# Graph edge sums, a three-layer softplus MLP, residual and layer norm

A Trainium2 kernel in raw Bass, and a series of changes to it. Each change is traced through the code, then its result is given.

The edge phase walks 1612 tiles of up to 128 edges in groups of up to eight: the scalar and vector engines split each feature tile into three bf16 parts, the tensor engine sums rows of equal node id, and Pool scatters the sums with accumulating DMAs into four zeroed DRAM tables. When `table_settled` shows that all scatters have landed, the sync engine loads the tables in 13 chunks into four `tab` slots that reuse `rows` and `feat`. Pool adds the four tables in pairs into `half`, the tensor engine transposes and sums the two halves and runs three linear layers, the scalar engine supplies the exponential and logarithm of the softplus and the first guess of the reciprocal deviation, and the vector engine completes both and does the residual and the statistics. Pool then normalises `xn` tile by tile and the sync engine stores it. Every order between engines is an explicit semaphore count.

## The reference

~~~python
import numpy as np
import jax
import jax.numpy as jnp
def _softmax(x, axis=-1):
    return jax.nn.softmax(x, axis=axis)
def _gelu(x):
    return jax.nn.gelu(x, approximate=True)
def _silu(x):
    return jax.nn.silu(x)
def _sigmoid(x):
    return jax.nn.sigmoid(x)
def _layernorm(x, axis=-1, eps=1e-05):
    m = jnp.mean(x, axis=axis, keepdims=True)
    v = jnp.var(x, axis=axis, keepdims=True)
    return (x - m) / jnp.sqrt(v + eps)
def _scatter_add(tgt, idx, src, axis=0):
    return tgt.at[idx].add(src)
def _segment_sum(src, seg, n):
    return jax.ops.segment_sum(src, seg, n)
kernel_name = 'mk_gnn_resnorm_d1_gnn_r8_99b27d'
def setup_inputs(seed: int=0):
    np.random.seed(seed)
    _w = jnp.asarray
    def _rec_inputs():
        import jax
        import jax.numpy as jnp
        _gk = jax.random.key(seed)
        x = -0.0003713 + 1 * jax.random.normal(jax.random.fold_in(_gk, 1), (6250, 128), jnp.float32)
        _s = jax.random.randint(jax.random.fold_in(_gk, 2), (100000,), 0, 6250, jnp.int32)
        _d = jax.random.randint(jax.random.fold_in(_gk, 3), (100000,), 0, 6250, jnp.int32)
        _loop = jnp.arange(6250, dtype=jnp.int32)
        src = jnp.concatenate([_s, _d, _loop])
        dst = jnp.concatenate([_d, _s, _loop])
        _o = jnp.argsort(dst, stable=True)
        src = src[_o]
        dst = dst[_o]
        edge_attr_128 = 5.93493e-05 + 1.00006 * jax.random.normal(jax.random.fold_in(_gk, 11), (206250, 128), jnp.float32)
        return (x, src, dst, edge_attr_128)
    x, src, dst, edge_attr_128 = _rec_inputs()
    def _L0_gnn_setup():
        import jax, jax.numpy as jnp
        import numpy as np
        N_NODES = 12500
        N_EDGES = 75000
        HIDDEN = 128
        key = jax.random.key(seed)
        ks = jax.random.split(key, 12)
        s = 0.05
        x = jax.random.normal(ks[0], (N_NODES, HIDDEN), dtype=jnp.float32)
        edge_index = jax.random.randint(ks[1], (2, N_EDGES), 0, N_NODES, dtype=jnp.int64)
        edge_features = jax.random.normal(ks[2], (N_EDGES, HIDDEN), dtype=jnp.float32)
        global_feat = jax.random.normal(ks[3], (1, HIDDEN), dtype=jnp.float32)
        W_c = jax.random.normal(ks[4], (3 * HIDDEN, HIDDEN), dtype=jnp.float32) * s
        b_c = jnp.zeros((HIDDEN,), dtype=jnp.float32)
        W1 = jax.random.normal(ks[5], (HIDDEN, HIDDEN), dtype=jnp.float32) * s
        b1 = jnp.zeros((HIDDEN,), dtype=jnp.float32)
        W2 = jax.random.normal(ks[6], (HIDDEN, HIDDEN), dtype=jnp.float32) * s
        b2 = jnp.zeros((HIDDEN,), dtype=jnp.float32)
        W3 = jax.random.normal(ks[7], (HIDDEN, HIDDEN), dtype=jnp.float32) * s
        b3 = jnp.zeros((HIDDEN,), dtype=jnp.float32)
        return {'x': x, 'edge_index': edge_index, 'edge_features': edge_features, 'global_feat': global_feat, 'W_c': W_c, 'b_c': b_c, 'W1': W1, 'b1': b1, 'W2': W2, 'b2': b2, 'W3': W3, 'b3': b3}
    _L0_gnn_all = _L0_gnn_setup()
    _L0_gnn_in = {k: v for k, v in _L0_gnn_all.items() if k in ('global_feat', 'W_c', 'b_c', 'W1', 'b1', 'W2', 'b2', 'W3', 'b3')}
    del _L0_gnn_all
    return {'x': x, 'src': src, 'dst': dst, 'edge_attr_128': edge_attr_128, 'L0_gnn_global_feat': _L0_gnn_in['global_feat'], 'L0_gnn_W_c': _L0_gnn_in['W_c'], 'L0_gnn_b_c': _L0_gnn_in['b_c'], 'L0_gnn_W1': _L0_gnn_in['W1'], 'L0_gnn_b1': _L0_gnn_in['b1'], 'L0_gnn_W2': _L0_gnn_in['W2'], 'L0_gnn_b2': _L0_gnn_in['b2'], 'L0_gnn_W3': _L0_gnn_in['W3'], 'L0_gnn_b3': _L0_gnn_in['b3']}
def reference(x, src, dst, edge_attr_128, L0_gnn_global_feat, L0_gnn_W_c, L0_gnn_b_c, L0_gnn_W1, L0_gnn_b1, L0_gnn_W2, L0_gnn_b2, L0_gnn_W3, L0_gnn_b3):
    import jax
    import jax.numpy as jnp
    def _L0_gnn_ref(x, edge_index, edge_features, global_feat, W_c, b_c, W1, b1, W2, b2, W3, b3):
        import jax, jax.numpy as jnp
        import numpy as np
        N_NODES = 12500
        N_EDGES = 75000
        HIDDEN = 128
        n = x.shape[0]
        row = edge_index[0]
        edge_aggr = jnp.zeros((n, HIDDEN), dtype=x.dtype).at[row].add(edge_features)
        reps = n // global_feat.shape[0]
        global_expand = jnp.repeat(global_feat, reps, axis=0)
        combined = jnp.concatenate([x, edge_aggr, global_expand], axis=-1) @ W_c + b_c
        h = jax.nn.softplus(combined @ W1 + b1)
        h = jax.nn.softplus(h @ W2 + b2)
        return h @ W3 + b3
    edge_index = jnp.stack([src, dst])
    x = _layernorm(x + _L0_gnn_ref(x, edge_index, edge_attr_128, L0_gnn_global_feat, L0_gnn_W_c, L0_gnn_b_c, L0_gnn_W1, L0_gnn_b1, L0_gnn_W2, L0_gnn_b2, L0_gnn_W3, L0_gnn_b3), axis=-1)
    return x
_drawn_inputs = setup_inputs
def setup_inputs(seed=0):
    import zlib
    import numpy as np
    out = dict(_drawn_inputs(seed))
    spreads = {'L0_gnn_b_c': (0.0, 0.8),
     'L0_gnn_b1': (0.0, 0.8),
     'L0_gnn_b2': (0.0, 0.303),
     'L0_gnn_b3': (0.0, 0.1)}
    factors = {}
    for name, (base, spread) in spreads.items():
        noise = np.random.default_rng([zlib.crc32(name.encode()), seed]).standard_normal(out[name].shape)
        drawn = base * np.exp(spread * noise) if base else spread * noise
        out[name] = jnp.asarray(drawn.astype(out[name].dtype))
    for name, factor in factors.items():
        out[name] = (out[name] * factor).astype(out[name].dtype)
    return out
~~~

## The kernel

This version passes the check below.

~~~python
import concourse.bass as bass
from concourse import mybir
from contextlib import ExitStack
def gnn_edge_sum_mlp_layernorm(nc, x, xT, src, feats, glob, W_c, b_c, W1, b1, W2, b2, W3, b3, out):
    fp32, bf16, i32 = mybir.dt.float32, mybir.dt.bfloat16, mybir.dt.int32
    ALU = mybir.AluOpType
    ACT = mybir.ActivationFunctionType
    P = 128
    N, D = x.shape
    E = src.shape[0]
    COLS = E // P
    REST = E - COLS * P
    TILES = COLS + 1
    QUAD = 4
    GROUP = 8
    QG = GROUP // QUAD
    SLOTS = 4
    BODIES = TILES // (SLOTS * GROUP)
    LEFT = TILES - BODIES * SLOTS * GROUP
    TAIL = [min(GROUP, LEFT - t) // QUAD for t in range(0, LEFT, GROUP)]
    PADDED = (BODIES * SLOTS + len(TAIL)) * GROUP
    TABLES = 4
    ORDER = [0, 0, 0, 0, 1, 0, 1, 0, 1, 2, 0, 1, 2, 0, 1, 2, 3, 1, 2, 3, 1, 2, 3, 2, 3, 1, 3, 2, 3, 2, 3, 3]
    NP_ = 125
    NT = N // NP_
    ROWS = P * NT
    assert NP_ * NT == N and ROWS >= N + P and LEFT % QUAD == 0 and QG == 2 and len(TAIL) == 2
    assert len(ORDER) == SLOTS * GROUP and all(ORDER.count(k) == len(ORDER) // TABLES for k in range(TABLES))
    EPS = 1e-5
    feats_v = feats[0:COLS * P, :].rearrange("(p t) f -> p (t f)", t=COLS)
    src_v = src[0:COLS * P].rearrange("(p t) -> p t", t=COLS)
    tables = [nc.dram_tensor(f"node_table{k}", (ROWS, D), fp32, kind="Internal").ap() for k in range(TABLES)]
    tables_v = [t.rearrange("(p t) f -> p (t f)", t=NT) for t in tables]
    x_v = x.rearrange("(p t) f -> p (t f)", t=NT)
    out_v = out.rearrange("(p t) f -> p (t f)", t=NT)
    ctx = ExitStack()
    with ctx:
        def sb(name, shape, dt=fp32):
            return ctx.enter_context(nc.sbuf_tensor(name, shape, dt))
        def sem(name):
            return ctx.enter_context(nc.semaphore(name))
        ids_i = sb("ids_i", [P, PADDED], i32)
        code_i = sb("code_i", [P, PADDED], mybir.dt.uint16)
        code16 = code_i[:, :].bitcast(mybir.dt.float16)
        code_f = sb("code_f", [P, PADDED])
        to_spare = sb("to_spare", [P, PADDED])
        code_now = sb("code_now", [P, SLOTS, GROUP], mybir.dt.float16)
        feat = sb("feat", [P, SLOTS, GROUP * D])
        parts = sb("parts", [P, 2, 3, GROUP * D], bf16)
        rest = sb("rest", [P, 2, GROUP * D])
        same = sb("same", [P, 2, QUAD * P], bf16)
        rows = sb("rows", [P, SLOTS, GROUP * D])
        moved = sb("moved", [P, SLOTS, GROUP])
        index = sb("index", [P, SLOTS, GROUP], i32)
        zeros = sb("zeros", [P, 10 * D])
        ident = sb("ident", [P, P])
        ident16 = sb("ident16", [P, P], mybir.dt.float16)
        spare_i = sb("spare_i", [P, 1], i32)
        spare_f = sb("spare_f", [P, 1])
        power_i = sb("power_i", [P, 1], i32)
        power = power_i[:, :].bitcast(fp32)
        power16 = sb("power16", [P, 1], bf16)
        limit = sb("limit", [P, 1])
        wc = sb("wc", [P, 3, D])
        w1 = sb("w1", [P, D])
        w2 = sb("w2", [P, D])
        w3 = sb("w3", [P, D])
        wcT = sb("wcT", [P, 2, D])
        wxa = sb("wxa", [P, 2, D])
        col_glob = sb("col_glob", [P, 1])
        col_bc = sb("col_bc", [P, 1])
        col_b1 = sb("col_b1", [P, 1])
        col_b2 = sb("col_b2", [P, 1])
        const_c = sb("const_c", [P, 1])
        const_1 = sb("const_1", [P, 1])
        b3row = sb("b3row", [1, D])
        b3all = sb("b3all", [P, D])
        ones = sb("ones", [1, P])
        eps = sb("eps", [P, 1])
        xn = sb("xn", [NP_, NT * D])
        xt = sb("xt", [P, NT * NP_])
        CH = 4
        chunks = [(c, min(CH, NT - c)) for c in range(0, NT, CH)]
        NCH = len(chunks)
        aggT = sb("aggT", [P, 2, CH * NP_])
        act_a = sb("act_a", [P, 2, 2, CH * NP_])
        act_z = sb("act_z", [P, 2, 2, CH * NP_])
        act_h = sb("act_h", [P, 2, 2, CH * NP_])
        stats = sb("stats", [P, 2, CH, 6])
        mv = sb("mv", [P, 2, CH, 2])
        var = sb("var", [P, 2, CH])
        logv = sb("logv", [P, 2, CH])
        guess = sb("guess", [P, 2, CH])
        newt = sb("newt", [P, 2, 3, CH])
        TSLOTS = 4
        assert 2 * TABLES * CH * D == SLOTS * GROUP * D and 4 * CH * D == 2 * GROUP * D
        tab = [buf[:, 2 * h:2 * h + 2, :].rearrange("p a (k n) -> p (a k) n", k=2)
               for buf in (rows, feat) for h in range(2)]
        half = rest[:, :, :].rearrange("p s (h n) -> p s h n", h=2)
        ps = ctx.enter_context(nc.psum_tensor("ps", [P, 8, 512], fp32))
        SPREAD, SUMS, COUNTS = 0, 2, 4
        TURN, LIN1, LIN2, LIN3 = 0, 2, 4, 6
        zeros_set = sem("zeros_set")
        ones_set = sem("ones_set")
        pads_set = sem("pads_set")
        consts_a = sem("consts_a")
        consts_set = sem("consts_set")
        spare_set = sem("spare_set")
        ident_cast = sem("ident_cast")
        ids_loaded = sem("ids_loaded")
        codes_made = sem("codes_made")
        codes_read = sem("codes_read")
        codes_staged = sem("codes_staged")
        spare_made = sem("spare_made")
        top_ready = sem("top_ready")
        rest_ready = sem("rest_ready")
        mid_ready = sem("mid_ready")
        low_ready = sem("low_ready")
        rest_zeroed = sem("rest_zeroed")
        ids_spread = sem("ids_spread")
        same_ready = sem("same_ready")
        summed = sem("summed")
        rows_ready = sem("rows_ready")
        moved_ready = sem("moved_ready")
        index_ready = sem("index_ready")
        weights_loaded = sem("weights_loaded")
        x_loaded = sem("x_loaded")
        turned_w = sem("turned_w")
        turned_w_copied = sem("turned_w_copied")
        const_c_done = sem("const_c_done")
        const_c_ready = sem("const_c_ready")
        folded = sem("folded")
        folded_ready = sem("folded_ready")
        const_1_done = sem("const_1_done")
        const_1_ready = sem("const_1_ready")
        b3_spread = sem("b3_spread")
        b3_ready = sem("b3_ready")
        xb_ready = sem("xb_ready")
        half_ready = sem("half_ready")
        shift_ready = sem("shift_ready")
        turned = sem("turned")
        aggT_ready = sem("aggT_ready")
        lin3_done = sem("lin3_done")
        resid_done = sem("resid_done")
        stats_done = sem("stats_done")
        aggr_done = sem("aggr_done")
        var_ready = sem("var_ready")
        logv_done = sem("logv_done")
        guess_ready = sem("guess_ready")
        newt_a = sem("newt_a")
        newt_b = sem("newt_b")
        newt_c = sem("newt_c")
        rstd_ready = sem("rstd_ready")
        normed = sem("normed")
        out_sent = sem("out_sent")
        feats_loaded = [sem(f"feats_loaded{s}") for s in range(SLOTS)]
        part_zeroed = [sem(f"part_zeroed{n}") for n in range(2)]
        table_settled = [sem(f"table_settled{k}") for k in range(TABLES)]
        tab_loaded = [sem(f"tab_loaded{s}") for s in range(TSLOTS)]
        lin_done = [sem(f"lin{n}_done") for n in (1, 2)]
        abs_done = [sem(f"abs{n}_done") for n in (1, 2)]
        exp_done = [sem(f"exp{n}_done") for n in (1, 2)]
        log_done = [sem(f"log{n}_done") for n in (1, 2)]
        hidden = [sem(f"hidden{n}_ready") for n in (1, 2)]
        def wait(eng, s, value):
            if not isinstance(value, int) or value > 0:
                eng.wait_ge(s, value)
        def over_groups(eng, do):
            for i in range(2):
                for s in range(SLOTS):
                    do(i, s, QG)
            with eng.Fori(2, BODIES) as i:
                for s in range(SLOTS):
                    do(i, s, QG)
            for s, quads in enumerate(TAIL):
                do(BODIES, s, quads)
        def groups(i, s, per=1):
            return i * (SLOTS * per) + s * per
        def is_last(i, s):
            return isinstance(i, int) and (i, s) == (BODIES, len(TAIL) - 1)
        def scatters(k, i, t):
            if isinstance(i, int) and i == 0:
                return ORDER[:t].count(k)
            return i * (SLOTS * GROUP // TABLES) + (t + TABLES - 1 - k) // TABLES
        def scattered_before(eng, i, s):
            if isinstance(i, int) and i == 0:
                return
            for k in range(TABLES):
                if isinstance(i, int) and i == 1:
                    wait(eng, table_settled[k], ORDER[:(s + 1) * GROUP].count(k) * 16)
                else:
                    eng.wait_ge(table_settled[k], groups(i, s + 1 - SLOTS, GROUP // TABLES * 16))
        ZC = 10
        WRITES = NT // ZC
        def zeroed(eng, n):
            eng.wait_ge(part_zeroed[n % 2], (n // 2 + 1) * 16)
        block = ctx.enter_context(nc.Block())
        @block.sync
        def _(sp):
            sp.dma_start(ids_i[:, 0:COLS], src_v).then_inc(ids_loaded, 16)
            sp.wait_ge(pads_set, 1)
            sp.dma_start(ids_i[0:REST, COLS:TILES], src[COLS * P:E].rearrange("(p t) -> p t", t=1))\
              .then_inc(ids_loaded, 16)
            def load(i, s):
                sp.dma_start(feat[:, s, :], feats_v[:, bass.ds(groups(i, s, GROUP * D), GROUP * D)])\
                  .then_inc(feats_loaded[s], 16)
            def load_x(t):
                sp.dma_start(xn[:, bass.ds(t * D, D)], x_v[:, bass.ds(t * D, D)]).then_inc(x_loaded, 16)
                sp.dma_start(xt[:, bass.ds(t * NP_, NP_)], xT[:, bass.ds(t * NP_, NP_)]).then_inc(x_loaded, 16)
            load(0, 0)
            load(0, 1)
            sp.wait_ge(zeros_set, 1)
            for n in range(TABLES * WRITES):
                k, j = divmod(n, WRITES)
                if n >= 2:
                    zeroed(sp, n - 2)
                sp.dma_start(tables_v[k][:, j * ZC * D:(j + 1) * ZC * D], zeros[:, :])\
                  .then_inc(part_zeroed[n % 2], 16)
                if n in (0, 2):
                    load(0, 2 + n // 2)
            load_x(0)
            assert BODIES == NT
            with sp.Fori(1, BODIES) as i:
                load_x(i)
                for s in range(SLOTS):
                    sp.wait_ge(rest_ready, groups(i, s + 1 - SLOTS))
                    load(i, s)
            for s, quads in enumerate(TAIL):
                sp.wait_ge(rest_ready, groups(BODIES, s + 1 - SLOTS))
                if not is_last(BODIES, s):
                    load(BODIES, s)
            n = (TAIL[-1] * QUAD - 1) * D
            at = groups(BODIES, s, GROUP * D)
            sp.dma_start(feat[:, s, 0:n], feats_v[:, at:at + n]).then_inc(feats_loaded[s], 16)
            sp.wait_ge(rest_zeroed, 1)
            sp.dma_start(feat[0:REST, s, n:n + D], feats[COLS * P:E, :]).then_inc(feats_loaded[s], 16)
            for k in range(TABLES):
                sp.wait_ge(table_settled[k], TILES // TABLES * 16)
            def store(c):
                t0, nt = chunks[c]
                sp.wait_ge(normed, t0 + nt)
                for a, b in ((0, 112), (112, NP_)):
                    sp.dma_start(out_v[a:b, t0 * D:(t0 + nt) * D], xn[a:b, t0 * D:(t0 + nt) * D])\
                      .then_inc(out_sent, 16)
            for c, (t0, nt) in enumerate(chunks):
                wait(sp, half_ready, 2 * (c + 1 - TSLOTS))
                for k in range(TABLES):
                    sp.dma_start(tab[c % TSLOTS][:, k, 0:nt * D], tables_v[k][:, t0 * D:(t0 + nt) * D])\
                      .then_inc(tab_loaded[c % TSLOTS], 16)
                if c >= 6:
                    store(c - 6)
            for c in range(NCH - 6, NCH):
                store(c)
            sp.wait_ge(out_sent, 32 * NCH)
        @block.gpsimd
        def _(pool):
            pool.iota(ids_i[:, COLS:PADDED], [[0, PADDED - COLS]], base=N, channel_multiplier=1)\
                .then_inc(pads_set, 1)
            pool.iota(spare_i[:, :], [[0, 1]], base=N, channel_multiplier=1).then_inc(consts_a, 1)
            pool.iota(power_i[:, :], [[0, 1]], base=(127 + 60) << 23, channel_multiplier=-(1 << 23))\
                .then_inc(consts_a, 1)
            pool.memset(ident[:, :], 0.0).then_inc(consts_a, 1)
            pool.wait_ge(consts_a, 3)
            pool.affine_select(out=ident[:, :], in_=ident[:, :], compare_op=ALU.not_equal, fill=1.0, base=0,
                               pattern=[[-1, P]], channel_multiplier=1).then_inc(consts_set, 1)
            def scatter(i, s, quads):
                pool.wait_ge(index_ready, groups(i, s + 1))
                for q in range(quads):
                    pool.wait_ge(rows_ready, groups(i, s, QG) + (q + 1))
                    for t in range(q * QUAD, (q + 1) * QUAD):
                        n = s * GROUP + t
                        first = isinstance(i, int) and i == 0
                        k = ORDER[n] if first else n % TABLES
                        if first and ORDER.index(k) == n:
                            zeroed(pool, (k + 1) * WRITES - 2)
                            zeroed(pool, (k + 1) * WRITES - 1)
                        wait(pool, table_settled[k], scatters(k, i, n) * 16)
                        if not isinstance(i, int):
                            pool.nop(nofuse=True)
                        pool.indirect_dma_start(
                            tables[k], bass.IndirectOffsetOnAxis(ap=index[:, s, t:t + 1], axis=0),
                            rows[:, s, t * D:(t + 1) * D], None, compute_op=ALU.add)\
                            .then_inc(table_settled[k], 16)
            over_groups(pool, scatter)
            def add_tables(c):
                nt = chunks[c][1]
                pool.wait_ge(tab_loaded[c % TSLOTS], 16 * TABLES * (c // TSLOTS + 1))
                wait(pool, turned, c - 1)
                for h in range(2):
                    pool.tensor_tensor(half[:, c % 2, h, 0:nt * D], tab[c % TSLOTS][:, 2 * h, 0:nt * D],
                                       tab[c % TSLOTS][:, 2 * h + 1, 0:nt * D], ALU.add).then_inc(half_ready, 1)
            def normalise(c):
                t0, nt = chunks[c]
                pool.wait_ge(shift_ready, c + 1)
                for t in range(nt):
                    part = xn[:, (t0 + t) * D:(t0 + t + 1) * D]
                    pool.tensor_scalar(part, part, newt[0:NP_, c % 2, 2, t:t + 1], newt[0:NP_, c % 2, 1, t:t + 1],
                                       ALU.mult, ALU.add).then_inc(normed, 1)
            for step in range(NCH + 4):
                if step < NCH:
                    add_tables(step)
                if step >= 4:
                    normalise(step - 4)
        @block.vector
        def _(dve):
            dve.memset(zeros[:, :], 0.0).then_inc(zeros_set, 1)
            dve.memset(ones[:, :], 1.0).then_inc(ones_set, 1)
            dve.memset(eps[:, :], EPS).then_inc(ones_set, 1)
            dve.wait_ge(consts_a, 3)
            dve.tensor_copy(spare_f[:, :], spare_i[:, :]).then_inc(spare_set, 1)
            dve.tensor_scalar(limit[:, :], power, 2.5, None, ALU.mult).then_inc(spare_set, 1)
            dve.wait_ge(consts_set, 1)
            dve.tensor_copy(ident16[:, :], ident[:, :]).then_inc(ident_cast, 1)
            dve.tensor_copy(power16[:, :], power).then_inc(ident_cast, 1)
            dve.wait_ge(ids_loaded, 32)
            dve.tensor_scalar(code_i[:, :], ids_i[:, :], 1024.0, None, ALU.add).then_inc(codes_made, 1)
            def stage(i, s):
                dve.tensor_copy(code_now[:, s % SLOTS, :], code16[:, bass.ds(groups(i, s, GROUP), GROUP)])\
                   .then_inc(codes_staged, 1)
            dve.wait_ge(codes_made, 1)
            stage(0, 0)
            stage(0, 1)
            dve.tensor_copy(code_f[:, :], code16).then_inc(codes_read, 1)
            dve.wait_ge(spare_set, 2)
            dve.tensor_scalar(to_spare[:, :], ids_i[:, :], -1.0, spare_f[:, :], ALU.mult, ALU.add)\
               .then_inc(spare_made, 1)
            dve.wait_ge(codes_read, 1)
            dve.wait_ge(spare_made, 1)
            def split_rest(i, s, n):
                dve.wait_ge(top_ready, groups(i, s + 1))
                dve.tensor_tensor(rest[:, s % 2, 0:n], feat[:, s % SLOTS, 0:n], parts[:, s % 2, 0, 0:n],
                                  ALU.subtract).then_inc(rest_ready, 1)
            def split_low(i, s, n):
                dve.wait_ge(mid_ready, groups(i, s + 1))
                dve.tensor_tensor(parts[:, s % 2, 2, 0:n], rest[:, s % 2, 0:n], parts[:, s % 2, 1, 0:n],
                                  ALU.subtract).then_inc(low_ready, 1)
            def compare(i, s, q):
                dve.wait_ge(ids_spread, groups(i, s, QG) + (q + 1))
                dve.tensor_tensor(
                    same[:, q, :].rearrange("p (t e) -> p t e", t=QUAD),
                    ps[:, SPREAD + q, :].rearrange("p (t e) -> p t e", t=QUAD),
                    code_f[:, bass.ds(groups(i, s, GROUP) + q * QUAD, QUAD)].unsqueeze(2).to_broadcast([P, QUAD, P]),
                    ALU.is_equal).then_inc(same_ready, 1)
            def number(i, s, quads):
                n = quads * QUAD
                at = bass.ds(groups(i, s, GROUP), n)
                dve.wait_ge(summed, groups(i, s, QG) + quads)
                dve.scalar_tensor_tensor(moved[:, s, 0:n], ps[:, COUNTS, s * GROUP:s * GROUP + n], limit[:, :],
                                         to_spare[:, at], ALU.is_ge, ALU.mult).then_inc(moved_ready, 1)
                scattered_before(dve, i, s)
                dve.wait_ge(moved_ready, groups(i, s + 1))
                dve.tensor_tensor(index[:, s, 0:n], moved[:, s, 0:n], ids_i[:, at], ALU.add)\
                   .then_inc(index_ready, 1)
            def mark(i, s, quads):
                tail = isinstance(i, int) and i == BODIES
                n = (TAIL[s + 1] * QUAD if tail and s + 1 < len(TAIL) else GROUP) * D
                if tail and s == 0:
                    end = TAIL[-1] * QUAD * D
                    dve.memset(feat[:, len(TAIL) - 1, end - D:end], 0.0).then_inc(rest_zeroed, 1)
                compare(i, s, 0)
                if not tail:
                    stage(i, s + 2)
                if not is_last(i, s):
                    split_rest(i, s + 1, n)
                if quads > 1:
                    compare(i, s, 1)
                if not is_last(i, s):
                    split_low(i, s + 1, n)
                number(i, s, quads)
            split_rest(0, 0, GROUP * D)
            split_low(0, 0, GROUP * D)
            over_groups(dve, mark)
            dve.wait_ge(x_loaded, 32 * NT)
            dve.wait_ge(b3_ready, 1)
            x3 = xn[:, :].rearrange("p (t f) -> p t f", f=D)
            dve.tensor_tensor(x3, x3, b3all[0:NP_, :].unsqueeze(1).to_broadcast([NP_, NT, D]), ALU.add)\
               .then_inc(xb_ready, 1)
            def copy_sums(c):
                n = chunks[c][1] * NP_
                dve.wait_ge(turned, c + 1)
                wait(dve, lin_done[0], c - 1)
                dve.tensor_copy(aggT[:, c % 2, 0:n], ps[:, TURN + c % 2, 0:n]).then_inc(aggT_ready, 1)
            def softplus(layer, c):
                n = chunks[c][1] * NP_
                dve.wait_ge(log_done[layer], c + 1)
                dve.scalar_tensor_tensor(act_h[:, layer, c % 2, 0:n], act_z[:, layer, c % 2, 0:n], 0.0,
                                         act_a[:, layer, c % 2, 0:n], ALU.max, ALU.add).then_inc(hidden[layer], 1)
            def residual(c):
                t0, nt = chunks[c]
                part = xn[:, t0 * D:(t0 + nt) * D]
                dve.wait_ge(lin3_done, c + 1)
                if c == 0:
                    dve.wait_ge(xb_ready, 1)
                dve.tensor_tensor(part, part, ps[0:NP_, LIN3 + c % 2, 0:nt * D], ALU.add).then_inc(resid_done, 1)
            def statistics(c):
                t0, nt = chunks[c]
                dve.wait_ge(resid_done, c + 1)
                for t in range(nt):
                    dve.bn_stats(stats[0:NP_, c % 2, t, :], xn[:, (t0 + t) * D:(t0 + t + 1) * D])\
                       .then_inc(stats_done, 1)
                for t in range(nt):
                    dve.wait_ge(stats_done, t0 + t + 1)
                    dve.bn_aggr(mv[0:NP_, c % 2, t, :], stats[0:NP_, c % 2, t, :]).then_inc(aggr_done, 1)
                dve.wait_ge(aggr_done, t0 + nt)
                dve.tensor_scalar(var[0:NP_, c % 2, 0:nt], mv[0:NP_, c % 2, 0:nt, 1], EPS, None, ALU.add)\
                   .then_inc(var_ready, 1)
            def rstd(c):
                t0, nt = chunks[c]
                s = c % 2
                r0, v = guess[0:NP_, s, 0:nt], var[0:NP_, s, 0:nt]
                sq, br, r = (newt[0:NP_, s, j, 0:nt] for j in range(3))
                dve.wait_ge(guess_ready, c + 1)
                if c >= 2:
                    dve.wait_ge(normed, sum(n for _, n in chunks[:c - 1]))
                dve.tensor_tensor(sq, r0, r0, ALU.mult).then_inc(newt_a, 1)
                dve.wait_ge(newt_a, c + 1)
                dve.tensor_tensor(br, sq, v, ALU.mult).then_inc(newt_b, 1)
                dve.wait_ge(newt_b, c + 1)
                dve.tensor_scalar(sq, br, -0.5, 1.5, ALU.mult, ALU.add).then_inc(newt_c, 1)
                dve.wait_ge(newt_c, c + 1)
                dve.tensor_tensor(r, sq, r0, ALU.mult).then_inc(rstd_ready, 1)
                dve.wait_ge(rstd_ready, c + 1)
                dve.scalar_tensor_tensor(br, mv[0:NP_, s, 0:nt, 0], -1.0, r, ALU.mult, ALU.mult)\
                   .then_inc(shift_ready, 1)
            for step in range(NCH + 4):
                for lag, part in ((0, copy_sums), (3, residual), (1, lambda c: softplus(0, c)), (3, statistics),
                                  (2, lambda c: softplus(1, c)), (4, rstd)):
                    if 0 <= step - lag < NCH:
                        part(step - lag)
        @block.scalar
        def _(act):
            act.preload_act_table_set("natural_log_exp_and_others")
            act.dma_start(wc[:, :, :], W_c.rearrange("(c k) m -> k c m", c=3)).then_inc(weights_loaded, 16)
            for w_sb, w in ((w1, W1), (w2, W2), (w3, W3)):
                act.dma_start(w_sb[:, :], w).then_inc(weights_loaded, 16)
            for c_sb, v in ((col_glob, glob.rearrange("a k -> (a k)")), (col_bc, b_c), (col_b1, b1), (col_b2, b2)):
                act.dma_start(c_sb[:, :], v.rearrange("(k a) -> k a", a=1)).then_inc(weights_loaded, 16)
            act.dma_start(b3row[:, :], b3.rearrange("(a k) -> a k", a=1)).then_inc(weights_loaded, 16)
            def split_top(i, s, n):
                act.wait_ge(feats_loaded[s % SLOTS], (i + s // SLOTS) * 16 + (32 if is_last(i, s) else 16))
                wait(act, summed, groups(i, s - 1, QG))
                act.activation(parts[:, s % 2, 0, 0:n], feat[:, s % SLOTS, 0:n], ACT.Copy).then_inc(top_ready, 1)
            def split_mid(i, s, n):
                act.wait_ge(rest_ready, groups(i, s + 1))
                act.activation(parts[:, s % 2, 1, 0:n], rest[:, s % 2, 0:n], ACT.Copy).then_inc(mid_ready, 1)
            def copy_rows(i, s, q):
                act.wait_ge(summed, groups(i, s, QG) + (q + 1))
                act.activation(rows[:, s, q * QUAD * D:(q + 1) * QUAD * D], ps[:, SUMS + q, :],
                               ACT.Copy).then_inc(rows_ready, 1)
            def move(i, s, quads):
                tail = isinstance(i, int) and i == BODIES
                n = (TAIL[s + 1] * QUAD if tail and s + 1 < len(TAIL) else GROUP) * D
                if not is_last(i, s):
                    split_top(i, s + 1, n)
                scattered_before(act, i, s)
                copy_rows(i, s, 0)
                if not is_last(i, s):
                    split_mid(i, s + 1, n)
                if quads > 1:
                    copy_rows(i, s, 1)
            split_top(0, 0, GROUP * D)
            split_mid(0, 0, GROUP * D)
            over_groups(act, move)
            act.wait_ge(turned_w, 1)
            act.activation(wcT[:, :, :], ps[:, 5, 0:2 * D], ACT.Copy).then_inc(turned_w_copied, 1)
            act.wait_ge(const_c_done, 1)
            act.activation(const_c[:, :], ps[:, 6, 0:1], ACT.Identity, bias=col_bc[:, :]).then_inc(const_c_ready, 1)
            act.wait_ge(b3_spread, 1)
            act.activation(b3all[:, :], ps[:, 7, 0:D], ACT.Copy).then_inc(b3_ready, 1)
            act.wait_ge(folded, 1)
            act.activation(wxa[:, :, :], ps[:, 5, 2 * D:4 * D], ACT.Copy).then_inc(folded_ready, 1)
            act.wait_ge(const_1_done, 1)
            act.activation(const_1[:, :], ps[:, 6, 1:2], ACT.Identity, bias=col_b1[:, :]).then_inc(const_1_ready, 1)
            act.wait_ge(const_1_ready, 1)
            def log1p_exp(layer, c):
                n = chunks[c][1] * NP_
                a = act_a[:, layer, c % 2, 0:n]
                act.wait_ge(lin_done[layer], c + 1)
                wait(act, hidden[layer], c - 1)
                z = ps[:, (LIN1, LIN2)[layer] + c % 2, 0:n]
                bias = (const_1, col_b2)[layer]
                act.activation(act_z[:, layer, c % 2, 0:n], z, ACT.Identity, bias=bias[:, :])
                act.activation(a, z, ACT.Abs, bias=bias[:, :]).then_inc(abs_done[layer], 1)
                act.wait_ge(abs_done[layer], c + 1)
                act.activation(a, a, ACT.Exp, scale=-1.0).then_inc(exp_done[layer], 1)
                act.wait_ge(exp_done[layer], c + 1)
                act.activation(a, a, ACT.Ln, bias=1.0).then_inc(log_done[layer], 1)
            def guess_rstd(c):
                nt = chunks[c][1]
                act.wait_ge(var_ready, c + 1)
                act.activation(logv[0:NP_, c % 2, 0:nt], var[0:NP_, c % 2, 0:nt], ACT.Ln).then_inc(logv_done, 1)
                act.wait_ge(logv_done, c + 1)
                wait(act, shift_ready, c - 1)
                act.activation(guess[0:NP_, c % 2, 0:nt], logv[0:NP_, c % 2, 0:nt], ACT.Exp, scale=-0.5)\
                   .then_inc(guess_ready, 1)
            for step in range(NCH + 4):
                if 0 <= step - 1 < NCH:
                    log1p_exp(0, step - 1)
                if 0 <= step - 2 < NCH:
                    log1p_exp(1, step - 2)
                if 0 <= step - 4 < NCH:
                    guess_rstd(step - 4)
        @block.tensor
        def _(pe):
            def spread(i, s, q):
                if q == 0:
                    pe.wait_ge(codes_staged, groups(i, s + 1))
                for t in range(QUAD):
                    mm = pe.matmul(ps[:, SPREAD + q, t * P:(t + 1) * P],
                                   code_now[:, s % SLOTS, q * QUAD + t:q * QUAD + t + 1].to_broadcast([P, P]),
                                   ident16[:, :], start=True, stop=True)
                mm.then_inc(ids_spread, 1)
            def sum_group(i, s, quads):
                pe.wait_ge(low_ready, groups(i, s + 1))
                for q in range(quads):
                    pe.wait_ge(same_ready, groups(i, s, QG) + (q + 1))
                    wait(pe, rows_ready, groups(i, s - 1, QG) + (q + 1))
                    for t in range(QUAD):
                        j = q * QUAD + t
                        matrix = same[:, q, t * P:(t + 1) * P]
                        for part in range(3):
                            pe.matmul(ps[:, SUMS + q, t * D:(t + 1) * D], matrix,
                                      parts[:, s % 2, part, j * D:(j + 1) * D], start=(part == 0), stop=(part == 2))
                        mm = pe.matmul(ps[:, COUNTS, s * GROUP + j:s * GROUP + j + 1], matrix, power16[:, :],
                                       start=True, stop=True)
                    mm.then_inc(summed, 1)
                    if not is_last(i, s) and not (isinstance(i, int) and i == BODIES and q >= TAIL[s + 1]):
                        spread(i, s + 1, q)
            pe.wait_ge(ident_cast, 2)
            for q in range(QG):
                spread(0, 0, q)
            over_groups(pe, sum_group)
            pe.wait_ge(weights_loaded, 16 * 9)
            pe.wait_ge(ones_set, 2)
            for part in range(2):
                mm = pe.matmul(ps[:, 5, part * D:(part + 1) * D], wc[:, part, :], ident[:, :], start=True, stop=True)
            mm.then_inc(turned_w, 1)
            pe.matmul(ps[:, 6, 0:1], wc[:, 2, :], col_glob[:, :], start=True, stop=True).then_inc(const_c_done, 1)
            pe.matmul(ps[:, 7, 0:D], ones[:, :], b3row[:, :], start=True, stop=True).then_inc(b3_spread, 1)
            pe.wait_ge(turned_w_copied, 1)
            for part in range(2):
                mm = pe.matmul(ps[:, 5, (2 + part) * D:(3 + part) * D], wcT[:, part, :], w1[:, :],
                               start=True, stop=True)
            mm.then_inc(folded, 1)
            pe.wait_ge(const_c_ready, 1)
            pe.matmul(ps[:, 6, 1:2], w1[:, :], const_c[:, :], start=True, stop=True).then_inc(const_1_done, 1)
            def turn(c):
                pe.wait_ge(half_ready, 2 * (c + 1))
                wait(pe, aggT_ready, c - 1)
                for t in range(chunks[c][1]):
                    for h in range(2):
                        mm = pe.matmul(ps[:, TURN + c % 2, t * NP_:(t + 1) * NP_],
                                       half[0:NP_, c % 2, h, t * D:(t + 1) * D], ident[0:NP_, 0:NP_],
                                       start=(h == 0), stop=(h == 1))
                mm.then_inc(turned, 1)
            def linear1(c):
                t0, nt = chunks[c]
                out1 = ps[:, LIN1 + c % 2, 0:nt * NP_]
                if c == 0:
                    pe.wait_ge(folded_ready, 1)
                    pe.wait_ge(const_1_ready, 1)
                    pe.wait_ge(x_loaded, 32 * NT)
                wait(pe, abs_done[0], c - 1)
                pe.matmul(out1, wxa[:, 0, :], xt[:, t0 * NP_:(t0 + nt) * NP_], start=True, stop=False)
                pe.wait_ge(aggT_ready, c + 1)
                pe.matmul(out1, wxa[:, 1, :], aggT[:, c % 2, 0:nt * NP_], start=False, stop=True)\
                  .then_inc(lin_done[0], 1)
            def linear2(c):
                n = chunks[c][1] * NP_
                pe.wait_ge(hidden[0], c + 1)
                wait(pe, abs_done[1], c - 1)
                pe.matmul(ps[:, LIN2 + c % 2, 0:n], w2[:, :], act_h[:, 0, c % 2, 0:n], start=True, stop=True)\
                  .then_inc(lin_done[1], 1)
            def linear3(c):
                pe.wait_ge(hidden[1], c + 1)
                wait(pe, resid_done, c - 1)
                for t in range(chunks[c][1]):
                    mm = pe.matmul(ps[0:NP_, LIN3 + c % 2, t * D:(t + 1) * D],
                                   act_h[:, 1, c % 2, t * NP_:(t + 1) * NP_], w3[:, :], start=True, stop=True)
                mm.then_inc(lin3_done, 1)
            for step in range(NCH + 3):
                for lag, part in enumerate((turn, linear1, linear2, linear3)):
                    if 0 <= step - lag < NCH:
                        part(step - lag)
def kernel(**inputs):
    import numpy as np
    import concourse.bacc as bacc
    from concourse import mybir as mb
    from concourse.bass_utils import run_bass_kernel_spmd
    nc = bacc.Bacc("TRN2", target_bir_lowering=False, num_devices=1)
    given = {
        "x": inputs["x"],
        "xT": np.asarray(inputs["x"]).reshape(125, 50, 128).transpose(2, 1, 0).reshape(128, 6250),
        "src": inputs["src"], "feats": inputs["edge_attr_128"],
        "glob": inputs["L0_gnn_global_feat"], "W_c": inputs["L0_gnn_W_c"], "b_c": inputs["L0_gnn_b_c"],
        "W1": inputs["L0_gnn_W1"], "b1": inputs["L0_gnn_b1"], "W2": inputs["L0_gnn_W2"],
        "b2": inputs["L0_gnn_b2"], "W3": inputs["L0_gnn_W3"], "b3": inputs["L0_gnn_b3"],
    }
    arrays, args = {}, []
    for name, a in given.items():
        a = np.ascontiguousarray(a)
        arrays[f"in_{name}"] = a
        args.append(nc.dram_tensor(f"in_{name}", a.shape, mb.dt.from_np(a.dtype), kind="ExternalInput").ap())
    args.append(nc.dram_tensor("out_rows", (6250, 128), mb.dt.float32, kind="ExternalOutput").ap())
    gnn_edge_sum_mlp_layernorm(nc, *args)
    r = run_bass_kernel_spmd(nc, [arrays], core_ids=[0])
    return r.results[0]["out_rows"]
~~~

## The check

Each version is built for the chip and then run in the instruction-level simulator with its race detector on. The run must end, and the outputs must be finite and agree with the reference within bounds. A version can fail by a data race (a PSUM bank conflict among them), a semaphore race, a deadlock, NaN or inf, wrong values, a read of memory that it has not written, or a refusal by the build. The simulator fills memory that was never written with NaN and refuses most reads of bytes that still belong to an earlier tile.

## Change 1, to the kernel above

~~~diff
--- before.py
+++ after.py
@@ -296,11 +296,11 @@
                     part = xn[:, (t0 + t) * D:(t0 + t + 1) * D]
                     pool.tensor_scalar(part, part, newt[0:NP_, c % 2, 2, t:t + 1], newt[0:NP_, c % 2, 1, t:t + 1],
                                        ALU.mult, ALU.add).then_inc(normed, 1)
-            for step in range(NCH + 4):
+            for step in range(NCH + 5):
                 if step < NCH:
                     add_tables(step)
-                if step >= 4:
-                    normalise(step - 4)
+                if step >= 5:
+                    normalise(step - 5)
         @block.vector
         def _(dve):
             dve.memset(zeros[:, :], 0.0).then_inc(zeros_set, 1)
@@ -472,6 +472,11 @@
             act.wait_ge(const_1_done, 1)
             act.activation(const_1[:, :], ps[:, 6, 1:2], ACT.Identity, bias=col_b1[:, :]).then_inc(const_1_ready, 1)
             act.wait_ge(const_1_ready, 1)
+            def copy_sums(c):
+                n = chunks[c][1] * NP_
+                act.wait_ge(turned, c + 1)
+                wait(act, lin_done[0], c - 1)
+                act.activation(aggT[:, c % 2, 0:n], ps[:, TURN + c % 2, 0:n], ACT.Copy).then_inc(aggT_ready, 1)
             def log1p_exp(layer, c):
                 n = chunks[c][1] * NP_
                 a = act_a[:, layer, c % 2, 0:n]
@@ -490,7 +495,7 @@
                 act.wait_ge(var_ready, c + 1)
                 act.activation(logv[0:NP_, c % 2, 0:nt], var[0:NP_, c % 2, 0:nt], ACT.Ln).then_inc(logv_done, 1)
                 act.wait_ge(logv_done, c + 1)
-                wait(act, shift_ready, c - 1)
+                wait(act, normed, c - 1)
                 act.activation(guess[0:NP_, c % 2, 0:nt], logv[0:NP_, c % 2, 0:nt], ACT.Exp, scale=-0.5)\
                    .then_inc(guess_ready, 1)
             for step in range(NCH + 4):
~~~

The change runs `normalise` one step later in the Pool loop, adds a `copy_sums` function to the scalar block, and makes `guess_rstd` wait on `normed` instead of `shift_ready`, with the value `c - 1` kept. Two things are to be checked: whether `rstd(c - 2)` has finished reading its `guess` slot before `guess_rstd(c)` overwrites it, and whether every wait on `normed` can still be met.

`rstd(c - 2)` reads its `guess` slot last in `dve.tensor_tensor(r, sq, r0, ALU.mult).then_inc(rstd_ready, 1)`, and the vector engine then waits for that increment. It stands in vector step c + 2; `statistics(c)`, which raises `var_ready` to c + 1, stands in step c + 3. So `act.wait_ge(var_ready, c + 1)` already orders the slot's overwrite after its last read. `normed` counts tiles, four per full chunk, and that order does not rest on it. The scalar loop does not call the new `copy_sums`, so the vector engine's copy alone still raises `aggT_ready`.

`wait(act, normed, c - 1)` needs a tile of chunk q = (c - 2) // 4. `normalise(q)` is in Pool step q + 5, behind `add_tables(q + 5)`, which needs `turn(q + 3)`. With q <= c - 2, all of this uses scalar work up to step c + 2, while `guess_rstd(c)` is in step c + 4.

`rstd(c)` needs `normalise(c - 2)`, the last reader of its `newt` slot, which Pool issues before `add_tables(c + 4)`. `store(c)` follows load c + 6, and `normalise(c)` stands behind `add_tables(c + 5)`. Pool step 17 runs `normalise(12)`, completing 50 tiles, so each wait is met.

Verdict: it passes the check.

Result: the version passed the check.

## Change 2, to the kernel above

This one passes the check and is taken as given; a later change starts from it.

~~~diff
--- before.py
+++ after.py
@@ -96,7 +96,10 @@
         assert 2 * TABLES * CH * D == SLOTS * GROUP * D and 4 * CH * D == 2 * GROUP * D
         tab = [buf[:, 2 * h:2 * h + 2, :].rearrange("p a (k n) -> p (a k) n", k=2)
                for buf in (rows, feat) for h in range(2)]
-        half = rest[:, :, :].rearrange("p s (h n) -> p s h n", h=2)
+        HSLOTS = 4
+        parts_f = parts[:, :, :, :].rearrange("p s j n -> p (s j n)").bitcast(fp32)
+        half = [rest[:, h, :].rearrange("p (h n) -> p h n", h=2) for h in range(2)] \
+            + [parts_f[:, h * 2 * CH * D:(h + 1) * 2 * CH * D].rearrange("p (h n) -> p h n", h=2) for h in range(2)]
         ps = ctx.enter_context(nc.psum_tensor("ps", [P, 8, 512], fp32))
         SPREAD, SUMS, COUNTS = 0, 2, 4
         TURN, LIN1, LIN2, LIN3 = 0, 2, 4, 6
@@ -236,6 +239,7 @@
             sp.dma_start(feat[0:REST, s, n:n + D], feats[COLS * P:E, :]).then_inc(feats_loaded[s], 16)
             for k in range(TABLES):
                 sp.wait_ge(table_settled[k], TILES // TABLES * 16)
+            STORE_LAG = 9
             def store(c):
                 t0, nt = chunks[c]
                 sp.wait_ge(normed, t0 + nt)
@@ -247,9 +251,9 @@
                 for k in range(TABLES):
                     sp.dma_start(tab[c % TSLOTS][:, k, 0:nt * D], tables_v[k][:, t0 * D:(t0 + nt) * D])\
                       .then_inc(tab_loaded[c % TSLOTS], 16)
-                if c >= 6:
-                    store(c - 6)
-            for c in range(NCH - 6, NCH):
+                if c >= STORE_LAG:
+                    store(c - STORE_LAG)
+            for c in range(NCH - STORE_LAG, NCH):
                 store(c)
             sp.wait_ge(out_sent, 32 * NCH)
         @block.gpsimd
@@ -285,9 +289,9 @@
             def add_tables(c):
                 nt = chunks[c][1]
                 pool.wait_ge(tab_loaded[c % TSLOTS], 16 * TABLES * (c // TSLOTS + 1))
-                wait(pool, turned, c - 1)
+                wait(pool, turned, c + 1 - HSLOTS)
                 for h in range(2):
-                    pool.tensor_tensor(half[:, c % 2, h, 0:nt * D], tab[c % TSLOTS][:, 2 * h, 0:nt * D],
+                    pool.tensor_tensor(half[c % HSLOTS][:, h, 0:nt * D], tab[c % TSLOTS][:, 2 * h, 0:nt * D],
                                        tab[c % TSLOTS][:, 2 * h + 1, 0:nt * D], ALU.add).then_inc(half_ready, 1)
             def normalise(c):
                 t0, nt = chunks[c]
@@ -296,11 +300,11 @@
                     part = xn[:, (t0 + t) * D:(t0 + t + 1) * D]
                     pool.tensor_scalar(part, part, newt[0:NP_, c % 2, 2, t:t + 1], newt[0:NP_, c % 2, 1, t:t + 1],
                                        ALU.mult, ALU.add).then_inc(normed, 1)
-            for step in range(NCH + 4):
-                if step < NCH:
-                    add_tables(step)
-                if step >= 4:
-                    normalise(step - 4)
+            for step in range(-2, NCH + 5):
+                if 0 <= step + 2 < NCH:
+                    add_tables(step + 2)
+                if step >= 5:
+                    normalise(step - 5)
         @block.vector
         def _(dve):
             dve.memset(zeros[:, :], 0.0).then_inc(zeros_set, 1)
@@ -550,7 +554,7 @@
                 for t in range(chunks[c][1]):
                     for h in range(2):
                         mm = pe.matmul(ps[:, TURN + c % 2, t * NP_:(t + 1) * NP_],
-                                       half[0:NP_, c % 2, h, t * D:(t + 1) * D], ident[0:NP_, 0:NP_],
+                                       half[c % HSLOTS][0:NP_, h, t * D:(t + 1) * D], ident[0:NP_, 0:NP_],
                                        start=(h == 0), stop=(h == 1))
                 mm.then_inc(turned, 1)
             def linear1(c):
~~~

## Change 3, on top of change 2

~~~diff
--- before.py
+++ after.py
@@ -251,9 +251,9 @@
                 for k in range(TABLES):
                     sp.dma_start(tab[c % TSLOTS][:, k, 0:nt * D], tables_v[k][:, t0 * D:(t0 + nt) * D])\
                       .then_inc(tab_loaded[c % TSLOTS], 16)
-                if c >= STORE_LAG:
-                    store(c - STORE_LAG)
-            for c in range(NCH - STORE_LAG, NCH):
+                if c >= 6:
+                    store(c - 6)
+            for c in range(NCH - 6, NCH):
                 store(c)
             sp.wait_ge(out_sent, 32 * NCH)
         @block.gpsimd
~~~

The change makes the sync engine call `store` six chunks behind the table loads instead of `STORE_LAG`, while the Pool loop keeps its order. Two things are to be checked: whether each `store` receives all of its output rows from `normalise` before sending them, and whether each wait on `normed` in `store` can be met with only the table loads issued before it.

`normalise` raises `normed` once per tile, and `store(c)` waits for `t0 + nt`, the tile count of chunks 0 to c. Its two DMAs take partitions 0 to 112 and 112 to 125, all of `NP_`. A store that passes its wait therefore has all its rows.

The Pool loop starts at step -2 and calls `add_tables(step + 2)` before `normalise(step - 5)`. `add_tables(0)` to `add_tables(6)` run in steps -2 to 4; step 5 calls `add_tables(7)` and only then `normalise(0)`. On the sync engine, iteration c = 6 issues load 6 and then meets `if c >= 6`, so `store(0)` waits for `normed` >= 4 while `normed` is 0. Load 7 belongs to the next iteration.

`add_tables(7)` waits for `tab_loaded[3]` at 16 * 4 * (7 // 4 + 1) = 128. Load 3 gave 64; the other 64 come from load 7. Pool waits for load 7, load 7 waits behind `store(0)`, `store(0)` waits for `normalise(0)`, and `normalise(0)` waits behind `add_tables(7)`. `half_ready` stays at 14, so `turn(7)`, which needs 16, stops the tensor engine too.

Verdict: it deadlocks.

Result: the version deadlocked.

~~~text
DeadlockException: Deadlock detected!
simulate(): machine quiescent with 10 timeline(s) still parked — deadlock:
  Core 0: PL waits for SP, SP waits for PL.
  The program has branches, so an instruction said to be still to come may never run.
  Core 0: PL is stuck at I-859 (EventSemaphore, just before kernel.py:294): tab_loaded3 (Sem166) is 64 and must be >= 128. SP I-198 (DMACopy, kernel.py:252) would add 16, but comes 2 instructions after I-195, where SP is stuck; 7 more instructions would add to it.
  Core 0: SP is stuck at I-195 (DMACopy, kernel.py:247): normed (Sem151) is 0 and must be >= 4. PL I-863 (TensorScalarPtr, kernel.py:301) would add 1, but comes 3 instructions after I-859, where PL is stuck; 49 more instructions would add to it.
[cut]
~~~

## Change 4, to the kernel above

~~~diff
--- before.py
+++ after.py
@@ -154,7 +154,7 @@
         normed = sem("normed")
         out_sent = sem("out_sent")
         feats_loaded = [sem(f"feats_loaded{s}") for s in range(SLOTS)]
-        part_zeroed = [sem(f"part_zeroed{n}") for n in range(2)]
+        tables_zeroed = [sem(f"table_zeroed{k}") for k in range(TABLES)]
         table_settled = [sem(f"table_settled{k}") for k in range(TABLES)]
         tab_loaded = [sem(f"tab_loaded{s}") for s in range(TSLOTS)]
         lin_done = [sem(f"lin{n}_done") for n in (1, 2)]
@@ -190,10 +190,6 @@
                     wait(eng, table_settled[k], ORDER[:(s + 1) * GROUP].count(k) * 16)
                 else:
                     eng.wait_ge(table_settled[k], groups(i, s + 1 - SLOTS, GROUP // TABLES * 16))
-        ZC = 10
-        WRITES = NT // ZC
-        def zeroed(eng, n):
-            eng.wait_ge(part_zeroed[n % 2], (n // 2 + 1) * 16)
         block = ctx.enter_context(nc.Block())
         @block.sync
         def _(sp):
@@ -210,14 +206,15 @@
             load(0, 0)
             load(0, 1)
             sp.wait_ge(zeros_set, 1)
-            for n in range(TABLES * WRITES):
-                k, j = divmod(n, WRITES)
+            ZC = 10
+            writes = [(k, j) for k in range(TABLES) for j in range(0, NT, ZC)]
+            for n, (k, j) in enumerate(writes):
                 if n >= 2:
-                    zeroed(sp, n - 2)
-                sp.dma_start(tables_v[k][:, j * ZC * D:(j + 1) * ZC * D], zeros[:, :])\
-                  .then_inc(part_zeroed[n % 2], 16)
-                if n in (0, 2):
-                    load(0, 2 + n // 2)
+                    k2, j2 = writes[n - 2]
+                    sp.wait_ge(tables_zeroed[k2], (j2 // ZC + 1) * 16)
+                sp.dma_start(tables_v[k][:, j * D:(j + ZC) * D], zeros[:, :]).then_inc(tables_zeroed[k], 16)
+                if (k, j) in ((0, 0), (0, 2 * ZC)):
+                    load(0, 2 if j == 0 else 3)
             load_x(0)
             assert BODIES == NT
             with sp.Fori(1, BODIES) as i:
@@ -272,8 +269,7 @@
                         first = isinstance(i, int) and i == 0
                         k = ORDER[n] if first else n % TABLES
                         if first and ORDER.index(k) == n:
-                            zeroed(pool, (k + 1) * WRITES - 2)
-                            zeroed(pool, (k + 1) * WRITES - 1)
+                            pool.wait_ge(tables_zeroed[k], 16 * (NT // 10))
                         wait(pool, table_settled[k], scatters(k, i, n) * 16)
                         if not isinstance(i, int):
                             pool.nop(nofuse=True)
~~~

The change counts the zeroing writes on one `tables_zeroed` semaphore per table instead of two `part_zeroed` semaphores that alternate between writes. Two things are to be checked: whether each value awaited in the sync engine's zeroing loop is reached only through the writes it stands for, given the writes in flight, and whether the Pool's wait before a table's first scatter covers all of that table's zeroing writes.

With `ZC = 10` and `NT` = 50, each table has five zeroing writes, and all five add 16 to the same `tables_zeroed[k]`. The loop issues write 0, (0, 0), and write 1, (0, 10), without a wait between them. At n = 2 it sets `k2, j2 = writes[0]` and waits for `tables_zeroed[0]` >= 16, meant as the completion of write 0. Write 1 is in flight on that semaphore too.

The Trainium skill's page "DMA: Bandwidth & Descriptors" says each DMA engine posts its own increments, and that two DMAs in flight on one semaphore can fill each other's count. Write 1 alone, or a mixture of both, can bring the value to 16. The wait does not identify write 0, which is a semaphore race at the first wait of the loop.

The Pool's wait for 16 * (50 // 10) = 80 takes all five writes, so it does cover the table. The loop's waits only limit the writes in flight, whose destinations are disjoint and whose source is the constant `zeros`; a chip would lose no data, but the check's rule on semaphores is broken.

Verdict: it fails with a semaphore race.

Result: the version failed with a semaphore race.

~~~text
SemaphoreRace: SP (I-62) waits for semaphore $157 table_zeroed0 >= 16, which can be met by SP (I-58) (incremented it to 16) and also by SP (I-60) (incremented it to 32): on hardware the wait may pass after either.
~~~
